# A change to a kernel

A Trainium2 kernel in raw Bass. Each change is traced through the code before it is run; then its result is given, and at the end why.

## The inputs

From the reference program:

~~~python
kernel_name = 'mk_seq_preln_d1_jaxref_r4_cf9b87'
~~~

The reference program's inputs, by name, type and shape:

~~~text
L0_attn_input_tensor: float32 [4, 1024, 256]
L0_attn_ln_gamma: float32 [256]
L0_attn_ln_beta: float32 [256]
L0_attn_W_in: float32 [256, 1160]
L0_attn_b_in: float32 [1160]
L0_attn_A_log: float32 [8]
L0_attn_D_skip: float32 [8]
L0_attn_dt_bias: float32 [8]
L0_attn_W_out: float32 [512, 256]
L0_attn_b_out: float32 [256]
L0_ffn_Wr: float32 [8, 256]
L0_ffn_br: float32 [8]
L0_ffn_Wl1: float32 [8, 256, 1024]
L0_ffn_bl1: float32 [8, 1024]
L0_ffn_Wl2: float32 [8, 512, 256]
L0_ffn_bl2: float32 [8, 256]
L0_ffn_biases_N: float32 [8]
~~~

## The kernel

This version passes the check below. Parts that the changes do not touch are left out, as marked.

~~~python
from contextlib import ExitStack
import concourse.bass as bass
from concourse import mybir
# ... lines 4 to 9 stand in the diff
AX_X = mybir.AxisListType.X
P = 128
D = 256
DK = D // P
INNER = 512
FB = INNER // P
HEADS = 8
HD = INNER // HEADS
STATE = 64
PROJ = 2 * INNER + 2 * STATE + HEADS
# ... lines 20 to 22 left out
CPS = SEQ // P
GC = 4
GT_ = GC * P
EPS = 1e-5
NE = 8
HID = 512
TOPK = 2
CHOICES = TOPK * CHUNKS
TILES = (TOPK * TOKENS + NE * (P - 1)) // P + 1
EB = 2 * HID + D
# ... lines 33 to 40 stand in the diff
    def did(self, ins):
        self.n += 1
        ins.then_inc(self.sem, 1)
        return self.n
    def wait(self, n=None):
        n = self.n if n is None else n
        self.eng.wait_ge(self.sem, self.per_round * self.r + (self.base + n) if self.per_round else self.base + n)
    def link(self, ins):
# ... lines 49 to 55 stand in the diff
            return c.enter_context(nc.sbuf_tensor(name, shape, dt))
        consts = {
            "ident": sb("ident", [P, P]), "le": sb("le", [P, P]), "gt": sb("gt", [P, P]),
# ... lines 59 to 68 stand in the diff
            "gather": sb("gather", [P, TPAD], U32), "scatter": sb("scatter", [P, TILES], U32),
# ... lines 70 to 80 stand in the diff
        return ctx.enter_context(nc.semaphore(name))
# ... lines 82 to 93 stand in the diff
    bouts = sb("bouts", [P, D])
    scratch, scratched = sb("scratch", [1, 2]), sem("scratched")
    xi, xr = sb("xi", [P, 2, GC, D]), sb("xr", [P, 2, GC, D])
    x1, u0 = sb("x1", [P, GC, D]), sb("u0", [P, GC, D])
# ... lines 98 to 113 stand in the diff
    st3, mv3, ve3, rs3 = sb("st3", [P, 6]), sb("mv3", [P, 2]), sb("ve3", [P, 1]), sb("rs3", [P, 1])
# ... lines 115 to 122 stand in the diff
    a_full, a_free, bd_ready, sp_ready, a_ready, sil_ready = (
        sem(n) for n in ("a_full", "a_free", "bd_ready", "sp_ready", "a_ready", "sil_ready"))
    segr_ready, seg_full, l_ready, g_full, gm_ready, m_ready = (
        sem(n) for n in ("segr_ready", "seg_full", "l_ready", "g_full", "gm_ready", "m_ready"))
    x_full, xs_ready, dtx_ready, wx_ready, dxs_ready = (
        sem(n) for n in ("x_full", "xs_ready", "dtx_ready", "wx_ready", "dxs_ready"))
    n_full, st_ready, yi_full, ye_full, y_ready, yt_full, gate_ready, o_full, xp_ready = (
        sem(n) for n in ("n_full", "st_ready", "yi_full", "ye_full", "y_ready", "yt_full", "gate_ready", "o_full",
                         "xp_ready"))
    stats3, rstd3, xf_ready, xft_full, xft_ready, sc_full, sc_ready = (
        sem(n) for n in ("stats3", "rstd3", "xf_ready", "xft_full", "xft_ready", "sc_full", "sc_ready"))
    dve_did, act_did, pool_did = sem("dve_did"), sem("act_did"), sem("pool_did")
    xg_dram = x.rearrange("(g c p) d -> g p c d", p=P, c=GC)
    zero_rows = out[TOKENS:TOKENS + P, :]
    NLOADS = 13
    def par(c):
        return c % 2
    def gpar(c):
        return (c // GC) % 2, c % GC
    def cnt(s, c):
        return s * CPS + (c + 1)
    def gcnt(s, g, per=1):
        return s * (2 * per) + per * (g + 1)
    block = ctx.enter_context(nc.Block())
    @block.sync
    def _(sp):
        def load_x(g_dram, half_):
            sp.dma_start(xi[:, half_], g_dram).then_inc(x_in[half_], 16)
# ... lines 151 to 166 stand in the diff
                    g = c // GC
                    sp.wait_ge(xr_ready, gcnt(s, g))
                    load_x(xg_dram[bass.ds(2 * s + (g + 2), 1)].rearrange("a p c d -> (a p) c d"), g)
                if 1 <= c <= CPS:
                    n = c - 1
                    sp.wait_ge(xp_ready, cnt(s, n))
                    sp.dma_start(out[bass.ds(s * SEQ + n * P, P), :], xp[:, par(n)]) \
                        .then_inc(xp_stored[par(n)], 16)
                    sp.wait_ge(xf_ready, cnt(s, n))
                    sp.dma_start(xf_dram[bass.ds(s * SEQ + n * P, P), :], xf[:, par(n)]) \
                        .then_inc(xf_stored[par(n)], 16)
        with sp.Fori(0, BATCH - 1) as s:
            body(s, False)
        body(BATCH - 1, True)
        for k in range(2):
# ... lines 182 to 188 stand in the diff
        pool.memset(wx[:, 0, 0:D], 0.0).then_inc(cleared, 1)
        for t, v in ((ident, 0.0), (le, 1.0), (gt, 1.0), (lt, 1.0), (ones, 1.0), (half, -0.5)):
            steps0.did(pool.memset(t[:], v))
        steps0.wait()
        for t, op, base, mult, step, fill in ((ident, ALU.not_equal, 0, 1, -1, 1.0), (le, ALU.is_ge, 0, -1, 1, 0.0),
                                              (gt, ALU.is_gt, 0, 1, -1, 0.0), (lt, ALU.is_gt, 0, -1, 1, 0.0)):
# ... lines 195 to 197 left out
        def rstd(dst, src, n, ready, value, done):
            pool.wait_ge(ready, value)
            pool.tensor_tensor(dst, src, half[:, 0:n], ALU.pow).then_inc(done, 1)
        def residual(s, g, steps, a, b):
            h = g % 2
            pool.wait_ge(x1_ready, gcnt(s, g))
            steps.link(pool.tensor_tensor(xr[:, h, a:b], xi[:, h, a:b], x1[:, a:b], ALU.add))
            ins = pool.tensor_tensor(xr[:, h, a:b], xr[:, h, a:b],
                                     bouts[:].unsqueeze(1).to_broadcast([P, b - a, D]), ALU.add)
            if b == GC:
                ins.then_inc(xr_ready, 1)
        def segment(s, n):
            h, k = gpar(n)
# ... lines 211 to 219 stand in the diff
            return t.unsqueeze(2).to_broadcast([P, HEADS, HD])
        def scaled(s, n):
            h, k = gpar(n)
            pool.wait_ge(xs_ready, cnt(s, n))
            pool.tensor_tensor(heads(dtx[:, par(n)]), heads(xs[:, par(n)]), per_head(dt[:, h, k]), ALU.mult) \
# ... lines 225 to 227 left out
            pool.wait_ge(a_free, gcnt(s, n // GC - 1, RING) + (GROUP_PRODUCTS.index("cum") + 3))
            pool.wait_ge(dtx_ready, cnt(s, n))
# ... lines 230 to 232 left out
        steps = Steps(pool, pool_did)
        rstd(rs1[:], ve1[:], GC, stats1, 1, rstd1)
        pool.wait_ge(c_load, 16 * NLOADS)
# ... lines 236 to 238 left out
        pool.wait_ge(c_const, 16)
        scaled(0, 0)
        def body(s, nxt):
            steps = Steps(pool, pool_did, base=1, per_round=POOL_LINKS, r=s)
            for c in range(CPS + 1):
                ahead = c < CPS - 1 or (nxt and c == CPS - 1)
                g = c // GC + 1
# ... lines 246 to 258 stand in the diff
        with pool.Fori(0, BATCH - 1) as s:
            body(s, True)
        body(BATCH - 1, False)
    @block.scalar
    def _(act):
        act.sem_inc(a_free, 2)
        act.sem_inc(xft_ready, 1)
        act.sem_inc(sc_ready, 1)
        for k in range(2):
            act.sem_inc(xp_stored[k], 16)
            act.sem_inc(xf_stored[k], 16)
        act.wait_ge(c_load, 16 * NLOADS)
# ... lines 271 to 276 stand in the diff
                if what not in parts:
                    continue
                src = pa[k % 2]
                if what != "bd":
# ... lines 281 to 287 stand in the diff
                    act.activation(spa[:], bd[:, h, :, STATE:], ACT.Abs).then_inc(act_did, 1)
                    act.activation(spr[:], bd[:, h, :, STATE:], ACT.Relu).then_inc(a_free, 1)
                    act.wait_ge(act_did, gcnt(s, g - 1, 2) + 2)
# ... lines 291 to 299 stand in the diff
                        .then_inc(a_free, 1)
                else:
                    f = int(what[1])
                    act.wait_ge(sil_ready, gcnt(s, g - 1, FB) + (f + 1))
                    act.activation(zh[:, f % 2], src[:], ACT.Identity, bias=bzh[:, f:f + 1], scale=0.5)
                    act.activation(th[:, f % 2], src[:], ACT.Tanh, bias=bzh[:, f:f + 1], scale=0.5) \
                        .then_inc(a_free, 1)
        def decay(s, n):
            act.wait_ge(seg_full, cnt(s, n))
# ... lines 309 to 314 stand in the diff
                .then_inc(xft_ready, 1)
            act.wait_ge(sc_full, cnt(s, n))
            act.activation(scores[:, bass.ds(s * CPS + n, 1)], ps[1][:, 0:NE].unsqueeze(1), ACT.Identity) \
                .then_inc(sc_ready, 1)
        group(0, 0, GROUP_PRODUCTS)
# ... lines 320 to 332 stand in the diff
            body(s, True)
        body(BATCH - 1, False)
    @block.vector
    def _(dve):
# ... lines 337 to 339 left out
        dve.wait_ge(nega_ready, 1)
        dve.wait_ge(masks, 10)
# ... lines 342 to 349 left out
        def normalise(dst, src, mv, rs, done):
            for k in range(GC):
                ins = dve.tensor_scalar(dst[:, k], src[:, k], mv[:, k, 0:1], rs[:, k:k + 1], ALU.subtract, ALU.mult)
            ins.then_inc(done, 1)
# ... lines 354 to 356 left out
        def first_norm(s, g, steps):
            dve.wait_ge(rstd1, gcnt(s, g))
            if not (isinstance(s, int) and 2 * s + g == 0):
                dve.wait_ge(xr_ready, gcnt(s, g - 1))
            normalise(x1, xi[:, g % 2], mv1, rs1, x1_ready)
            dve.wait_ge(x1_ready, gcnt(s, g))
            stats(x1, ve2, mv2, steps, stats2)
        def second_norm(s, g):
            dve.wait_ge(rstd2, gcnt(s, g))
# ... lines 366 to 377 stand in the diff
            dve.tensor_tensor(bd[:, g % 2], pa[0][:, 0:n].rearrange("p (c n) -> p c n", c=GC),
                              bdts[:].unsqueeze(1).to_broadcast([P, GC, STATE + HEADS]), ALU.add).then_inc(bd_ready, 1)
        def silu(s, g):
            for f in range(FB):
                dve.wait_ge(a_free, gcnt(s, g - 1, RING) + (GROUP_PRODUCTS.index(f"z{f}") + 3))
                dve.scalar_tensor_tensor(sil[:, g % 2, f], th[:, f % 2], 1.0, zh[:, f % 2], ALU.add, ALU.mult) \
                    .then_inc(sil_ready, 1)
# ... lines 385 to 393 stand in the diff
                              gm[:, par(n)].unsqueeze(1).to_broadcast([P, HEADS, P]), ALU.mult).then_inc(m_ready, 1)
        def state(s, n, steps):
            h, k = gpar(n)
            dve.wait_ge(n_full, s * (CPS - 1) + (n + 1))
            if n == 0:
                dve.tensor_copy(hst[:, 1], pg[0:STATE, :]).then_inc(st_ready, 1)
# ... lines 400 to 402 left out
            steps.link(dve.tensor_tensor(new.rearrange("p (h d) -> p h d", h=HEADS),
                                         hst[:, par(n)].rearrange("p (h d) -> p h d", h=HEADS),
                                         ex[0:STATE, h, 2, k].unsqueeze(2).to_broadcast([STATE, HEADS, HD]), ALU.mult))
            dve.tensor_tensor(new, new, pg[0:STATE, :], ALU.add).then_inc(st_ready, 1)
        def gate(s, n):
# ... lines 408 to 415 stand in the diff
            dve.wait_ge(o_full, cnt(s, n))
            dve.wait_ge(xp_stored[par(n)], s * (8 * CPS) + 16 * (n // 2 + 1))
            dve.tensor_tensor(xp[:, par(n)], po[:, 0:D], xr[:, h, k], ALU.add).then_inc(xp_ready, 1)
            dve.wait_ge(xp_ready, cnt(s, n))
            a = steps.did(dve.bn_stats(st3[:], xp[:, par(n)]))
# ... lines 421 to 424 left out
        def last_norm(s, n):
            dve.wait_ge(rstd3, cnt(s, n))
            dve.wait_ge(xf_stored[par(n)], s * (8 * CPS) + 16 * (n // 2 + 1))
            dve.tensor_scalar(xf[:, par(n)], xp[:, par(n)], mv3[:, 0:1], rs3[:], ALU.subtract, ALU.mult) \
                .then_inc(xf_ready, 1)
        def output(s, n, steps):
            h, k = gpar(n)
            dve.wait_ge(yi_full, cnt(s, n))
            dve.wait_ge(dxs_ready, cnt(s, n))
            yy = y[:, par(n)]
            if n:
                dve.wait_ge(ye_full, s * (CPS - 1) + n)
                steps.link(dve.tensor_tensor(yy.rearrange("p (h d) -> p h d", h=HEADS),
                                             po[:].rearrange("p (h d) -> p h d", h=HEADS),
                                             ex[:, h, 0, k].unsqueeze(2).to_broadcast([P, HEADS, HD]), ALU.mult))
                steps.link(dve.tensor_tensor(yy, py[:], yy, ALU.add))
                dve.tensor_tensor(yy, yy, dxs[:, par(n)], ALU.add).then_inc(y_ready, 1)
# ... lines 442 to 456 stand in the diff
            steps = Steps(dve, dve_did, base=base, per_round=per_round, r=s)
            for c in range(CPS):
# ... lines 459 to 525 stand in the diff
                    for j, m in enumerate((le, gt, ones)):
                        ins = pe.matmul(dst[:, j * n:(j + 1) * n], m[:], aa[:, h].rearrange("p c n -> p (c n)"),
                                        start=True, stop=True)
# ... lines 529 to 562 stand in the diff
            pe.wait_ge(gm_ready, cnt(s, n))
            pe.matmul(pg[0:STATE, :], bd[:, h, k, 0:STATE], wx[:, par(n)], start=True, stop=True).then_inc(n_full, 1)
        def transposed(s, n):
            pe.wait_ge(y_ready, cnt(s, n))
            for f in range(FB):
                ins = pe.transpose(py[:, f * P:(f + 1) * P], y[:, par(n), f * P:(f + 1) * P], ident[:])
            ins.then_inc(yt_full, 1)
# ... lines 570 to 577 stand in the diff
            pe.wait_ge(dtx_ready, cnt(s, n))
            for hh in range(HEADS):
                ins = pe.matmul(py[:, hh * HD:(hh + 1) * HD], lm[:, par(n), hh], dtx[:, par(n), hh * HD:(hh + 1) * HD],
                                start=True, stop=True)
            ins.then_inc(yi_full, 1)
        def across(s, n):
            h, k = gpar(n)
            pe.wait_ge(st_ready, s * (CPS - 1) + n)
            pe.wait_ge(xp_ready, cnt(s, n - 1))
            pe.matmul(po[:], ct[:, h, k * P:(k + 1) * P], hst[:, par(n)], start=True, stop=True).then_inc(ye_full, 1)
        def turn_xf(s, n, exps):
            pe.wait_ge(xf_ready, cnt(s, n))
            pe.wait_ge(l_ready, cnt(s, exps))
            pe.wait_ge(sc_ready, s * CPS + (n + 1))
            for d in range(DK):
                ins = pe.transpose(ps[0][:, d * P:(d + 1) * P], xf[:, par(n), d * P:(d + 1) * P], ident[:])
            ins.then_inc(xft_full, 1)
        def router(s, n):
            pe.wait_ge(xft_ready, s * CPS + (n + 2))
            for d in range(DK):
                ins = pe.matmul(ps[1][:, 0:NE], xft[:, par(n), d], wrs[:, d], start=d == 0, stop=d == DK - 1)
            ins.then_inc(sc_full, 1)
# ... lines 600 to 602 left out
        def body(s, nxt):
            for c in range(CPS):
                ahead = c < CPS - 1 or nxt
# ... lines 606 to 609 left out
                if ahead:
                    inner_x(s, c + 1)
                    scores_cb(s, c + 1)
                if c:
                    out_proj(s, c - 1)
# ... lines 615 to 625 stand in the diff
            out_proj(s, CPS - 1)
            turn_xf(s, CPS - 2, CPS if nxt else CPS - 1)
            router(s, CPS - 2)
            turn_xf(s, CPS - 1, CPS if nxt else CPS - 1)
            router(s, CPS - 1)
# ... lines 631 to 638 stand in the diff
        return ctx.enter_context(nc.semaphore(name))
    lt, ones = consts["lt"], consts["ones"]
    te = [P, CHUNKS, NE]
# ... lines 642 to 650 left out
    before = [sb("before0", te), sb("before1", te)]
# ... lines 652 to 663 left out
    hot_r = sb("hot_r", [P, RINGS, P])
    named = sb("named", [P, 2, TILES])
    empty, dest = sb("empty", [P, TILES]), sb("dest", [P, TILES])
# ... lines 667 to 674 stand in the diff
    @block.sync
    def _(sp):
# ... lines 677 to 689 stand in the diff
                                        (iota_r[:], [[1, P]], 0, 0), (iota_t[:], [[1, TILES]], 0, 0),
                                        (token1[:], [[0, TOPK], [P, CHUNKS]], 1, 1), (spare[:], [[0, 1]], TOKENS + 1, 1)):
            pool.iota(t, pattern=pattern, base=start, channel_multiplier=mult,
                      allow_small_or_imprecise_dtypes=True).then_inc(iotas, 1)
        pool.memset(tab["gather"][:, TILES:], 0)
        pool.memset(tab["expert"][:, TILES:], 0).then_inc(iotas, 1)
        pool.wait_ge(iotas, 7)
        pool.wait_ge(tf_ready, 1)
        pool.tensor_tensor(hot_t[:, :, 0], hot_t[:, :, 0],
                           token1[:].rearrange("p k c -> p (k c)").unsqueeze(2).to_broadcast([P, CHOICES, TILES]),
                           ALU.mult).then_inc(id_ready, 1)
    @block.scalar
    def _(act):
        act.wait_ge(e_in, 1)
        act.activation(wts[:], wts[:], ACT.Exp).then_inc(e_out, 1)
    @block.vector
    def _(dve):
        steps = Steps(dve, did)
# ... lines 708 to 712 left out
        dve.wait_ge(b_in, 16)
# ... lines 714 to 717 left out
        dve.tensor_copy(eb3[:, 2], eb_rest[:]).then_inc(b_out, 1)
        dve.wait_ge(rows_in, 32)
        do(dve.tensor_tensor(scores[:], scores[:], per_expert(brs), ALU.add))
        do(dve.tensor_reduce(top[:], scores[:], AX_X, ALU.max))
        dve.tensor_tensor(wts[:], scores[:], per_chunk(top[:]), ALU.subtract).then_inc(e_in, 1)
        do(dve.tensor_tensor(biased[:], scores[:], per_expert(bns), ALU.add))
        dve.wait_ge(iotas, 7)
# ... lines 725 to 732 left out
        dve.tensor_tensor(chosen[:], pick[:, 0], pick[:, 1], ALU.add).then_inc(chosen_ready, 1)
        dve.wait_ge(e_out, 1)
# ... lines 735 to 743 left out
        dve.wait_ge(counted, 1)
        do(dve.tensor_copy(before[0][:], pt[:, 0:CHUNKS * NE].rearrange("p (c e) -> p c e", e=NE)))
        src, far = 0, 1
        while far < CHUNKS:
# ... lines 748 to 750 left out
            src, far = 1 - src, 2 * far
# ... lines 752 to 779 left out
        dve.tensor_tensor(hot_t[:, :, 1], hot_t[:, :, 0],
                          val[:].rearrange("p k c -> p (k c)").unsqueeze(2).to_broadcast([P, CHOICES, TILES]),
                          ALU.mult).then_inc(tf_ready, 1)
# ... lines 783 to 799 left out
    def _(pe):
        flat = chosen[:].rearrange("p c e -> p (c e)")
        pe.wait_ge(chosen_ready, 1)
        pe.matmul(pr[:, 0:CHUNKS * NE], lt[:], flat, start=True, stop=True)
        pe.matmul(pt[:, 0:CHUNKS * NE], ones[:], flat, start=True, stop=True).then_inc(counted, 1)
# ... lines 805 to 810 left out
def experts(nc, ctx, consts, tab, w1s, w2s, b3, xf_dram, out):
    def sb(name, shape, dt=F32):
        return ctx.enter_context(nc.sbuf_tensor(name, shape, dt))
    def sem(name):
        return ctx.enter_context(nc.semaphore(name))
    def bank(name):
        return ctx.enter_context(nc.psum_tensor(name, [P, 512], F32))
# ... lines 818 to 831 left out
        sem(n) for n in ("start", "ig_ready", "gathered_", "xt_full", "xt_ready", "e_a_full", "h_full", "tanh_ready", "hh_ready",
                         "ht_full", "ht_ready", "y_full", "wt_ready", "yw_ready", "is_ready", "ones_ready",
                         "sg_ready"))
# ... lines 835 to 871 left out
    def _(act):
# ... lines 873 to 876 left out
        def tanh(i, j):
            act.wait_ge(a_full, UNROLL * i + (j + 1))
            act.activation(tg[:, j % 2], pa_[j % 2][:], ACT.Tanh, scale=0.5).then_inc(tanh_ready, 1)
        def ht_copy(i, j):
            act.wait_ge(ht_full, UNROLL * i + (j + 1))
            act.activation(ht[:, j % 2].rearrange("p f t -> p (f t)"), pht[:], ACT.Identity).then_inc(ht_ready, 1)
# ... lines 883 to 896 left out
    def _(dve):
        dve.memset(ones3[:], 1.0).then_inc(ones_ready, 1)
        def swiglu(i, j):
            b = j % 2
            dve.wait_ge(tanh_ready, UNROLL * i + (j + 1))
            dve.scalar_tensor_tensor(sg[:, b], tg[:, b], 1.0, pa_[b][:], ALU.add, ALU.mult).then_inc(sg_ready, 1)
            dve.wait_ge(sg_ready, UNROLL * i + (j + 1))
            dve.wait_ge(h_full, UNROLL * i + (j + 1))
            dve.scalar_tensor_tensor(hh[:, b], sg[:, b], 0.5, pb_[b][:], ALU.mult, ALU.mult).then_inc(hh_ready, 1)
        def weigh(i, j):
            b = j % 2
            dve.tensor_copy(wt[:, b:b + 1], tab["weight"][:, bass.ds(UNROLL * i + j, 1)]).then_inc(wt_ready, 1)
# ... lines 909 to 912 left out
            dve.tensor_scalar(yw[:, b], pyy[:, 0:D], wt[:, b:b + 1], None, ALU.mult).then_inc(yw_ready, 1)
# ... lines 914 to 924 left out
    def _(pe):
        pe.sem_inc(xt_full, 1)
        pe.wait_ge(ones_ready, 1)
        def transpose_x(i, j, guard=True):
# ... lines 929 to 932 left out
            for d in range(DK):
                ins = pe.transpose(pxt[:, d * P:(d + 1) * P], xg[:, k, d * P:(d + 1) * P], ident[:])
            ins.then_inc(xt_full, 1)
        def expert(i, j):
            return pe.value_load(tab["expert"][0:1, bass.ds(UNROLL * i + j, 1)], min_val=0, max_val=NE - 1)
        def up(i, j, half, guard=True):
# ... lines 939 to 943 left out
            dst = (pa_[b], pb_[b])[half]
            pe.matmul(dst[:], ones3[:], b3[:, bass.ds(e * EB + half * HID, HID)], start=True, stop=False)
            for d in range(DK):
                ins = pe.matmul(dst[:], xt[:, b, d],
                                w1s[:, bass.ds(e, 1), d, half * HID:(half + 1) * HID]
                                .rearrange("p a n -> p (a n)"), start=False, stop=d == DK - 1)
            ins.then_inc((a_full, h_full)[half], 1)
        def transpose_h(i, j):
# ... lines 952 to 955 left out
            for f in range(FB):
                ins = pe.transpose(pht[:, f * P:(f + 1) * P], hh[:, b, f * P:(f + 1) * P], ident[:])
            ins.then_inc(ht_full, 1)
        def down(i, j):
# ... lines 960 to 965 left out
            for f in range(FB):
                ins = pe.matmul(pyy[:, 0:D], ht[:, b, f], w2s[:, bass.ds(e, 1), f].rearrange("p a n -> p (a n)"),
                                start=False, stop=f == FB - 1)
            ins.then_inc(y_full, 1)
# ... lines 970 to 988 left out
def kernel(**inputs):
# ... lines 990 to 996 left out
    b_in, w_in = arr("attn_b_in"), arr("attn_W_in")
    n_b = 2 * INNER
    w_in = np.concatenate([w_in[:, :n_b], w_in[:, n_b + STATE:n_b + 2 * STATE], w_in[:, n_b:n_b + STATE],
                           w_in[:, n_b + 2 * STATE:]], axis=1)
    laid = {
        "x": arr("attn_input_tensor").reshape(TOKENS, D),
# ... lines 1003 to 1009 stand in the diff
        "dtb": arr("attn_dt_bias").reshape(1, HEADS), "bout": arr("attn_b_out").reshape(1, D),
        "wr": blocks(arr("ffn_Wr").T), "br": arr("ffn_br").reshape(1, NE), "bn": arr("ffn_biases_N").reshape(1, NE),
        "w1": arr("ffn_Wl1").reshape(NE, DK, P, 2 * HID).transpose(2, 0, 1, 3),
        "w2": arr("ffn_Wl2").reshape(NE, FB, P, D).transpose(2, 0, 1, 3),
        "eb": np.concatenate([arr("ffn_bl1"), arr("ffn_bl2")], axis=1).reshape(P, NE * EB // P),
# ... lines 1015 to 1020 left out
    build(nc, out=out, **aps)
    r = run_bass_kernel_spmd(nc, [{"in_" + k: v for k, v in laid.items()}], core_ids=[0])
    return r.results[0]["out_rows"][:TOKENS].reshape(BATCH, SEQ, D)
~~~

## The check

Each version is built for the chip and then run in the instruction-level simulator with its race detector on. The run must end, and the outputs must be finite and agree with the reference within bounds. A version can fail by a data race, a semaphore race, a deadlock, NaN or inf, wrong values, a read of memory that it has not written, or a refusal by the build. The simulator fills memory that was never written with NaN and refuses most reads of bytes that still belong to an earlier tile.

## Change 1, to the kernel above

~~~diff
--- before.py
+++ after.py
@@ -4,6 +4,7 @@
 ALU = mybir.AluOpType
 ACT = mybir.ActivationFunctionType
 F32 = mybir.dt.float32
+F32R = mybir.dt.float32r
 BF16 = mybir.dt.bfloat16
 I32 = mybir.dt.int32
 U32 = mybir.dt.uint32
@@ -33,8 +34,8 @@
 UNROLL = 4
 AHEAD = 3
 TPAD = TILES + AHEAD + 1
-RING = 10
-GROUP_PRODUCTS = ["u0", "u1", "bd", "bt", "ct", "cum", "z0", "z1", "z2", "z3"]
+GROUP_PRODUCTS = ["u0", "u1", "bd", "cb", "cum", "z0", "z1", "z2", "z3"]
+RING = len(GROUP_PRODUCTS)
 class Steps:
     def __init__(self, eng, sem, base=0, per_round=0, r=0):
         self.eng, self.sem, self.base, self.per_round, self.r, self.n = eng, sem, base, per_round, r, 0
@@ -49,7 +50,11 @@
         self.wait(self.did(ins))
 def wait_here(eng, scratch):
     eng.tensor_tensor(scratch[:, 0:1], scratch[:, 1:2], scratch[:, 1:2], ALU.add)
-def build(nc, x, win, wout, gam, bet, bz, bbc, bx, bdt, alog, dskip, dtb, bout, wr, br, bn, w1, w2, eb, out):
+def split_matmul(pe, dst, lhs, rhs, start, stop):
+    pe.matmul(dst, lhs[1], rhs[0], start=start, stop=False)
+    pe.matmul(dst, lhs[0], rhs[1], start=False, stop=False)
+    return pe.matmul(dst, lhs[0], rhs[0], start=False, stop=stop)
+def build(nc, x, win, wout, gam, bet, bz, bcb, bx, bdt, alog, dskip, dtb, bout, wr, br, bn, w1, w2, eb, out):
     xf_dram = nc.dram_tensor("xf_dram", (TOKENS, D), F32, kind="Internal").ap()
     with ExitStack() as ctx:
         def sb(name, shape, dt=F32, c=ctx):
@@ -59,10 +64,10 @@
             "lt": sb("lt", [P, P]), "ones": sb("ones", [P, P]), "half": sb("half", [P, 8]),
         }
         scores = sb("scores", [P, CHUNKS, NE])
+        with ExitStack() as c:
+            mamba(nc, c, consts, scores, xf_dram, x, win, wout, gam, bet, bz, bcb, bx, bdt, alog, dskip, dtb,
+                  bout, wr, out)
         w1s = sb("w1s", [P, NE, DK, 2 * HID])
-        with ExitStack() as c:
-            mamba(nc, c, consts, scores, w1s, xf_dram, x, win, wout, gam, bet, bz, bbc, bx, bdt, alog, dskip, dtb,
-                  bout, wr, w1, out)
         w2s = sb("w2s", [P, NE, FB, D])
         b3 = sb("b3", [3, NE * EB], BF16)
         tab = {
@@ -70,11 +75,11 @@
             "weight": sb("weight", [P, TILES]), "expert": sb("expert", [1, TPAD], I32),
         }
         with ExitStack() as c:
-            route(nc, c, consts, scores, tab, w2s, b3, w2, eb, br, bn)
+            route(nc, c, consts, scores, tab, w1s, w2s, b3, w1, w2, eb, br, bn)
         with ExitStack() as c:
             experts(nc, c, consts, tab, w1s, w2s, b3, xf_dram, out)
-def mamba(nc, ctx, consts, scores, w1s, xf_dram, x, win, wout, gam, bet, bz, bbc, bx, bdt, alog, dskip, dtb, bout,
-          wr, w1, out):
+def mamba(nc, ctx, consts, scores, xf_dram, x, win, wout, gam, bet, bz, bcb, bx, bdt, alog, dskip, dtb, bout,
+          wr, out):
     def sb(name, shape, dt=F32):
         return ctx.enter_context(nc.sbuf_tensor(name, shape, dt))
     def sem(name):
@@ -82,12 +87,13 @@
     def bank(name):
         return ctx.enter_context(nc.psum_tensor(name, [P, 512], F32))
     ident, le, gt, lt, ones, half = (consts[k] for k in ("ident", "le", "gt", "lt", "ones", "half"))
-    wins = sb("wins", [P, DK, PROJ])
-    wouts = sb("wouts", [P, FB, D])
+    winp = [sb(f"win_{n}", [P, DK, PROJ], F32R) for n in ("high", "low")]
+    woutp = [sb(f"wout_{n}", [P, FB, D], F32R) for n in ("high", "low")]
+    gtr = sb("gtr", [P, P], F32R)
     wrs = sb("wrs", [P, DK, NE])
     gams, bets = sb("gams", [P, DK]), sb("bets", [P, DK])
     bzs, bzh = sb("bzs", [P, FB]), sb("bzh", [P, FB])
-    bbcs = sb("bbcs", [STATE, 2])
+    bcbs = sb("bcbs", [2 * STATE, 1])
     bxs = sb("bxs", [P, INNER])
     bdts, dtbs = sb("bdts", [P, STATE + HEADS]), sb("dtbs", [P, HEADS])
     alogs, nega, dsk = sb("alogs", [P, HEADS]), sb("nega", [P, HEADS]), sb("dsk", [P, HEADS])
@@ -98,16 +104,21 @@
     st = sb("st", [P, GC, 6])
     mv1, mv2 = sb("mv1", [P, GC, 2]), sb("mv2", [P, GC, 2])
     ve1, ve2, rs1, rs2 = (sb(n, [P, GC]) for n in ("ve1", "ve2", "rs1", "rs2"))
-    ut = sb("ut", [P, 2, DK, GT_])
+    ut = sb("ut", [P, DK, GT_])
+    utp = [sb(f"ut_{n}", [P, 2, DK, GT_], F32R) for n in ("high", "low")]
     zh, th = sb("zh", [P, 2, GT_]), sb("th", [P, 2, GT_])
     sil = sb("sil", [P, 2, FB, GT_])
     bt, ct = sb("bt", [STATE, 2, GT_]), sb("ct", [STATE, 2, GT_])
     bd = sb("bd", [P, 2, GC, STATE + HEADS])
     spa, spe, spl, spr = (sb(n, [P, GC, HEADS]) for n in ("spa", "spe", "spl", "spr"))
     dt, aa = sb("dt", [P, 2, GC, HEADS]), sb("aa", [P, 2, GC, HEADS])
+    aap = [sb(f"aa_{n}", [P, 2, GC, HEADS], F32R) for n in ("high", "low")]
     ex = sb("ex", [P, 2, 3, GC, HEADS])
-    xs, dtx, wx, dxs, y, gT = (sb(n, [P, 2, INNER]) for n in ("xs", "dtx", "wx", "dxs", "y", "gT"))
-    segr, lm = sb("segr", [P, 2, HEADS, P]), sb("lm", [P, 2, HEADS, P])
+    xs, dtx, wx, dxs, y = (sb(n, [P, 2, INNER]) for n in ("xs", "dtx", "wx", "dxs", "y"))
+    gT = sb("gT", [P, INNER])
+    gTp = [sb(f"gT_{n}", [P, 2, INNER], F32R) for n in ("high", "low")]
+    segr = [sb(f"segr_{n}", [P, HEADS, P], F32R) for n in ("high", "low")]
+    lm = sb("lm", [P, 2, HEADS, P])
     gm = sb("gm", [P, 2, P])
     hst = sb("hst", [STATE, 2, INNER])
     xp, xf, xft = sb("xp", [P, 2, D]), sb("xf", [P, 2, D]), sb("xft", [P, 2, DK, P])
@@ -115,8 +126,14 @@
     pa = [bank("pa0"), bank("pa1")]
     ps = [bank("ps0"), bank("ps1")]
     px, pg, py, po = bank("px"), bank("pg"), bank("py"), bank("po")
-    c_const, c_load, c_w1, masks = sem("c_const"), sem("c_load"), sem("c_w1"), sem("masks")
-    cleared, nega_ready = sem("cleared"), sem("nega_ready")
+    raw = sil[:].rearrange("p a f t -> p (a f t)")
+    win_raw = raw[:, 0:DK * PROJ].rearrange("p (d n) -> p d n", d=DK)
+    wout_raw = raw[:, DK * PROJ:DK * PROJ + FB * D].rearrange("p (f n) -> p f n", f=FB)
+    c_const, c_load, masks = sem("c_const"), sem("c_load"), sem("masks")
+    cleared, nega_ready, high_ready, parts_ready = (
+        sem(n) for n in ("cleared", "nega_ready", "high_ready", "parts_ready"))
+    ut_ready, uh_ready, ul_ready, ah_ready, gt_ready, gh_ready = (
+        sem(n) for n in ("ut_ready", "uh_ready", "ul_ready", "ah_ready", "gt_ready", "gh_ready"))
     x_in, xp_stored, xf_stored = ([sem(f"{n}{k}") for k in range(2)] for n in ("x_in", "xp_stored", "xf_stored"))
     stats1, rstd1, x1_ready, xr_ready, stats2, rstd2, u0_ready = (
         sem(n) for n in ("stats1", "rstd1", "x1_ready", "xr_ready", "stats2", "rstd2", "u0_ready"))
@@ -151,16 +168,14 @@
         def row(a):
             return a.partition_broadcast(P)
         load_x(xg_dram[0], 0)
-        for dst, src in ((gams[:], gam), (bets[:], bet), (wins[:, :, 0:PROJ], win), (bzs[:], bz), (bbcs[:], bbc),
+        for dst, src in ((gams[:], gam), (bets[:], bet), (win_raw, win), (bzs[:], bz), (bcbs[:], bcb),
                          (bdts[:], row(bdt[0])), (dtbs[:], row(dtb[0])), (bxs[:], row(bx[0])),
                          (alogs[:], row(alog[0])), (dsk[:], row(dskip[0])), (bouts[:], row(bout[0])),
-                         (wrs[:], wr), (wouts[:], wout)):
+                         (wrs[:], wr), (wout_raw, wout)):
             sp.dma_start(dst, src).then_inc(c_load, 16)
         load_x(xg_dram[1], 1)
         sp.wait_ge(cleared, 1)
         sp.dma_start(zero_rows, wx[:, 0, 0:D]).then_inc(c_const, 16)
-        for e in range(NE):
-            sp.dma_start(w1s[:, e], w1[:, e]).then_inc(c_w1, 16)
         def body(s, last):
             for c in range(CPS + 2):
                 if c % GC == 0 and c < CPS and not last:
@@ -182,7 +197,6 @@
             sp.wait_ge(xp_stored[k], 16 * (CHUNKS // 2 + 1))
             sp.wait_ge(xf_stored[k], 16 * (CHUNKS // 2 + 1))
         sp.wait_ge(c_const, 16)
-        sp.wait_ge(c_w1, 16 * NE)
     @block.gpsimd
     def _(pool):
         steps0 = Steps(pool, masks)
@@ -211,9 +225,11 @@
             pool.wait_ge(a_ready, gcnt(s, n // GC))
             if n:
                 pool.wait_ge(seg_full, cnt(s, n - 1))
-            pool.tensor_tensor(segr[:, par(n)], le[:].unsqueeze(1).to_broadcast([P, HEADS, P]),
-                               aa[:, h, k].unsqueeze(2).to_broadcast([P, HEADS, P]), ALU.mult) \
-                .then_inc(segr_ready, 1)
+            for part in range(2):
+                ins = pool.tensor_tensor(segr[part][:], le[:].unsqueeze(1).to_broadcast([P, HEADS, P]),
+                                         aap[part][:, h, k].bitcast(F32).unsqueeze(2).to_broadcast([P, HEADS, P]),
+                                         ALU.mult)
+            ins.then_inc(segr_ready, 1)
         def heads(t):
             return t.rearrange("p (h d) -> p h d", h=HEADS)
         def per_head(t):
@@ -246,13 +262,14 @@
                 prepares = c < CPS and (g == 1 or nxt)
                 if ahead:
                     segment(s, c + 1)
+                if prepares and c % GC == 1:
+                    rstd(rs2[:], ve2[:], GC, stats2, gcnt(s, g), rstd2)
+                if ahead:
                     scaled(s, c + 1)
                 if prepares and c % GC == 0:
                     rstd(rs1[:], ve1[:], GC, stats1, gcnt(s, g), rstd1)
                 if c:
                     rstd(rs3[:], ve3[:], 1, stats3, cnt(s, c - 1), rstd3)
-                if prepares and c % GC == 0:
-                    rstd(rs2[:], ve2[:], GC, stats2, gcnt(s, g), rstd2)
                 if prepares and c % GC in (1, 2):
                     a = 2 * (c % GC - 1)
                     residual(s, g, steps, a, a + 2)
@@ -271,6 +288,10 @@
         act.mul(bzh[:], bzs[:], 0.5).then_inc(act_did, 1)
         act.activation(nega[:], alogs[:], ACT.Exp).then_inc(nega_ready, 1)
         act.wait_ge(act_did, 1)
+        act.activation(winp[0][:], win_raw, ACT.Identity).then_inc(high_ready, 1)
+        act.activation(woutp[0][:], wout_raw, ACT.Identity).then_inc(high_ready, 1)
+        act.wait_ge(masks, 10)
+        act.activation(gtr[:], gt[:], ACT.Identity).then_inc(high_ready, 1)
         def group(s, g, parts):
             h = g % 2
             for k, what in enumerate(GROUP_PRODUCTS):
@@ -281,7 +302,9 @@
                     act.wait_ge(a_full, gcnt(s, g - 1, RING) + (k + 1))
                 if what in ("u0", "u1"):
                     d = int(what[1])
-                    act.activation(ut[:, h, d], src[:], ACT.Identity, bias=bets[:, d:d + 1],
+                    act.activation(ut[:, d], src[:], ACT.Identity, bias=bets[:, d:d + 1],
+                                   scale=gams[:, d:d + 1])
+                    act.activation(utp[0][:, h, d], src[:], ACT.Identity, bias=bets[:, d:d + 1],
                                    scale=gams[:, d:d + 1]).then_inc(a_free, 1)
                 elif what == "bd":
                     act.wait_ge(bd_ready, gcnt(s, g))
@@ -291,9 +314,9 @@
                     act.activation(spe[:], spa[:], ACT.Exp, scale=-1.0).then_inc(act_did, 1)
                     act.wait_ge(act_did, gcnt(s, g - 1, 2) + 3)
                     act.activation(spl[:], spe[:], ACT.Ln, bias=1.0).then_inc(sp_ready, 1)
-                elif what in ("bt", "ct"):
-                    j = int(what == "ct")
-                    act.activation((bt, ct)[j][:, h], src[0:STATE, :], ACT.Identity, bias=bbcs[:, j:j + 1]) \
+                elif what == "cb":
+                    act.activation(ct[:, h], src[0:STATE, :], ACT.Identity, bias=bcbs[0:STATE])
+                    act.activation(bt[:, h], src[STATE:2 * STATE, :], ACT.Identity, bias=bcbs[STATE:2 * STATE]) \
                         .then_inc(a_free, 1)
                 elif what == "cum":
                     act.activation(ex[:, h].rearrange("p a c n -> p (a c n)"), src[:, 0:3 * GC * HEADS], ACT.Exp) \
@@ -309,6 +332,9 @@
             act.activation(lm[:, par(n), 0:4], ps[0][:].rearrange("p (h i) -> p h i", h=4), ACT.Exp)
             act.activation(lm[:, par(n), 4:8], ps[1][:].rearrange("p (h i) -> p h i", h=4), ACT.Exp) \
                 .then_inc(l_ready, 1)
+        def gate_high(s, n):
+            act.wait_ge(gt_ready, cnt(s, n))
+            act.activation(gTp[0][:, par(n)], gT[:], ACT.Identity).then_inc(gh_ready, 1)
         def router(s, n):
             act.wait_ge(xft_full, cnt(s, n))
             act.activation(xft[:, par(n)].rearrange("p d t -> p (d t)"), ps[0][:, 0:D], ACT.Identity) \
@@ -320,13 +346,18 @@
         decay(0, 0)
         def body(s, nxt):
             for c in range(CPS):
+                g, k = c // GC + 1, c % GC
+                if c:
+                    gate_high(s, c - 1)
                 if c < CPS - 1 or nxt:
                     decay(s, c + 1)
+                if k == 1 and (g == 1 or nxt):
+                    group(s, g, ["u0", "u1"])
                 if c >= 2:
                     router(s, c - 2)
-                g, k = c // GC + 1, c % GC
                 if g == 1 or nxt:
                     group(s, g, STAGES[k])
+            gate_high(s, CPS - 1)
             router(s, CPS - 2)
             router(s, CPS - 1)
         with act.Fori(0, BATCH - 1) as s:
@@ -366,12 +397,19 @@
             if not (isinstance(s, int) and 2 * s + g == 0):
                 dve.wait_ge(a_full, gcnt(s, g - 2, RING) + 2)
             normalise(u0, x1, mv2, rs2, u0_ready)
+        def low_u(s, g):
+            for d in range(DK):
+                dve.wait_ge(a_free, gcnt(s, g - 1, RING) + (d + 3))
+                dve.tensor_tensor(utp[1][:, g % 2, d], ut[:, d], utp[0][:, g % 2, d].bitcast(F32), ALU.subtract) \
+                    .then_inc(ul_ready, 1)
         def steps_dt(s, g, steps):
             h = g % 2
             dve.wait_ge(sp_ready, gcnt(s, g))
             steps.link(dve.tensor_tensor(dt[:, h], spr[:], spl[:], ALU.add))
-            dve.scalar_tensor_tensor(aa[:, h], dt[:, h], -1.0, nega[:].unsqueeze(1).to_broadcast([P, GC, HEADS]),
-                                     ALU.mult, ALU.mult).then_inc(a_ready, 1)
+            steps.link(dve.scalar_tensor_tensor(aa[:, h], dt[:, h], -1.0,
+                                                nega[:].unsqueeze(1).to_broadcast([P, GC, HEADS]), ALU.mult, ALU.mult))
+            steps.link(dve.tensor_copy(aap[0][:, h], aa[:, h]))
+            dve.tensor_tensor(aap[1][:, h], aa[:, h], aap[0][:, h].bitcast(F32), ALU.subtract).then_inc(a_ready, 1)
         def by_token(s, g):
             n = GC * (STATE + HEADS)
             dve.wait_ge(a_full, gcnt(s, g - 1, RING) + (GROUP_PRODUCTS.index("bd") + 1))
@@ -385,9 +423,10 @@
         def inner_x(s, n):
             dve.wait_ge(x_full, cnt(s, n))
             dve.tensor_tensor(xs[:, par(n)], px[:], bxs[:], ALU.add).then_inc(xs_ready, 1)
-        def mixing(s, n):
+        def masked(s, n):
             dve.wait_ge(g_full, cnt(s, n))
             dve.tensor_tensor(gm[:, par(n)], pg[:, 0:P], le[:], ALU.mult).then_inc(gm_ready, 1)
+        def mixing(s, n):
             dve.wait_ge(gm_ready, cnt(s, n))
             dve.wait_ge(l_ready, cnt(s, n))
             dve.tensor_tensor(lm[:, par(n)], lm[:, par(n)],
@@ -408,8 +447,13 @@
             h, k = gpar(n)
             dve.wait_ge(yt_full, cnt(s, n))
             dve.wait_ge(sil_ready, gcnt(s, n // GC, FB) + 2)
-            dve.tensor_tensor(gT[:, par(n)].rearrange("p (f t) -> p f t", f=FB),
+            dve.tensor_tensor(gT[:].rearrange("p (f t) -> p f t", f=FB),
                               py[:].rearrange("p (f t) -> p f t", f=FB), sil[:, h, :, k * P:(k + 1) * P], ALU.mult) \
+                .then_inc(gt_ready, 1)
+        def gate_low(s, n):
+            dve.wait_ge(gh_ready, cnt(s, n))
+            dve.wait_ge(gt_ready, cnt(s, n))
+            dve.tensor_tensor(gTp[1][:, par(n)], gT[:], gTp[0][:, par(n)].bitcast(F32), ALU.subtract) \
                 .then_inc(gate_ready, 1)
         def residual(s, n, steps):
             h, k = gpar(n)
@@ -442,15 +486,20 @@
             else:
                 dve.tensor_tensor(yy, py[:], dxs[:, par(n)], ALU.add).then_inc(y_ready, 1)
         steps = Steps(dve, dve_did)
+        dve.wait_ge(high_ready, 2)
+        dve.tensor_tensor(winp[1][:], win_raw, winp[0][:].bitcast(F32), ALU.subtract).then_inc(parts_ready, 1)
+        dve.tensor_tensor(woutp[1][:], wout_raw, woutp[0][:].bitcast(F32), ALU.subtract).then_inc(parts_ready, 1)
         first_stats(0, 0, steps)
         first_norm(0, 0, steps)
         second_norm(0, 0)
-        dve.wait_ge(c_load, 16 * NLOADS)
+        low_u(0, 0)
+        dve.wait_ge(parts_ready, 2)
         steps.link(dve.tensor_tensor(bdts[:, STATE:], bdts[:, STATE:], dtbs[:], ALU.add))
         by_token(0, 0)
         steps_dt(0, 0, steps)
         silu(0, 0)
         inner_x(0, 0)
+        masked(0, 0)
         mixing(0, 0)
         base = steps.n
         def body(s, nxt, per_round):
@@ -459,67 +508,74 @@
                 ahead = c < CPS - 1 or nxt
                 g, k = c // GC + 1, c % GC
                 prepares = g == 1 or nxt
+                if c:
+                    gate(s, c - 1)
                 if c < CPS - 1:
                     state(s, c, steps)
                 if c:
-                    gate(s, c - 1)
+                    gate_low(s, c - 1)
                 if prepares and k == 1:
                     second_norm(s, g)
                 if ahead:
                     inner_x(s, c + 1)
+                    masked(s, c + 1)
                 if prepares and k == 0:
                     first_stats(s, g, steps)
                 if prepares and k == 2:
                     steps_dt(s, g, steps)
                 if c:
                     residual(s, c - 1, steps)
+                if prepares and k == 1:
+                    low_u(s, g)
                 output(s, c, steps)
                 if c:
                     last_norm(s, c - 1)
+                if ahead:
+                    mixing(s, c + 1)
                 if prepares and k == 0:
                     first_norm(s, g, steps)
-                if ahead:
-                    mixing(s, c + 1)
                 if prepares and k == 1:
                     by_token(s, g)
                 if prepares and k == 3:
                     silu(s, g)
             gate(s, CPS - 1)
+            gate_low(s, CPS - 1)
             residual(s, CPS - 1, steps)
             last_norm(s, CPS - 1)
             return steps.n
-        DVE_STEPS = 2 * (4 * GC + 1) + (CPS - 2) + 2 * CPS + 2 * (CPS - 1)
+        DVE_STEPS = 2 * (4 * GC + 3) + (CPS - 2) + 2 * CPS + 2 * (CPS - 1)
         with dve.Fori(0, BATCH - 1) as s:
             assert body(s, True, DVE_STEPS) == DVE_STEPS
         body(BATCH - 1, False, DVE_STEPS)
     @block.tensor
     def _(pe):
         pe.wait_ge(masks, 10)
-        pe.wait_ge(c_load, 16 * NLOADS)
+        pe.wait_ge(high_ready, 3)
+        pe.wait_ge(parts_ready, 2)
         def group(s, g, parts):
             h = g % 2
             for k, what in enumerate(GROUP_PRODUCTS):
                 if what not in parts:
                     continue
                 dst = pa[k % 2]
-                pe.wait_ge(a_free, gcnt(s, g - 1, RING) + (k + 1))
+                pe.wait_ge(a_free, gcnt(s, g - 1, RING) + max(k + 1, 2))
                 if what in ("u0", "u1"):
                     d = int(what[1])
                     pe.wait_ge(u0_ready, gcnt(s, g))
                     for c in range(GC):
                         ins = pe.transpose(dst[:, c * P:(c + 1) * P], u0[:, c, d * P:(d + 1) * P], ident[:])
                 elif what == "bd":
-                    pe.wait_ge(a_free, gcnt(s, g - 1, RING) + 4)
+                    pe.wait_ge(ul_ready, gcnt(s, g, 2))
                     n0 = STATE + HEADS
                     for c in range(GC):
                         for d in range(DK):
-                            ins = pe.matmul(dst[:, c * n0:(c + 1) * n0], ut[:, h, d, c * P:(c + 1) * P],
-                                            wins[:, d, PROJ - n0:PROJ], start=d == 0, stop=d == DK - 1)
-                elif what in ("bt", "ct"):
-                    j = 2 * INNER + STATE * int(what == "bt")
+                            ins = split_matmul(pe, dst[:, c * n0:(c + 1) * n0],
+                                               [u[:, h, d, c * P:(c + 1) * P] for u in utp],
+                                               [w[:, d, PROJ - n0:PROJ] for w in winp], d == 0, d == DK - 1)
+                elif what == "cb":
                     for d in range(DK):
-                        ins = pe.matmul(dst[0:STATE, :], wins[:, d, j:j + STATE], ut[:, h, d], start=d == 0,
-                                        stop=d == DK - 1)
+                        ins = split_matmul(pe, dst[:], [w[:, d, 2 * INNER:2 * INNER + 2 * STATE] for w in winp],
+                                           [u[:, h, d] for u in utp], d == 0, d == DK - 1)
                 elif what == "cum":
                     pe.wait_ge(a_ready, gcnt(s, g))
                     n = GC * HEADS
@@ -529,34 +585,35 @@
                 else:
                     f = int(what[1])
                     for d in range(DK):
-                        ins = pe.matmul(dst[:], wins[:, d, f * P:(f + 1) * P], ut[:, h, d], start=d == 0,
-                                        stop=d == DK - 1)
+                        ins = split_matmul(pe, dst[:], [w[:, d, f * P:(f + 1) * P] for w in winp],
+                                           [u[:, h, d] for u in utp], d == 0, d == DK - 1)
                 ins.then_inc(a_full, 1)
         def inner_x(s, n):
             h, k = gpar(n)
             if n:
                 pe.wait_ge(xs_ready, cnt(s, n - 1))
             for d in range(DK):
-                ins = pe.matmul(px[:], ut[:, h, d, k * P:(k + 1) * P], wins[:, d, INNER:2 * INNER], start=d == 0,
-                                stop=d == DK - 1)
+                ins = split_matmul(pe, px[:], [u[:, h, d, k * P:(k + 1) * P] for u in utp],
+                                   [w[:, d, INNER:2 * INNER] for w in winp], d == 0, d == DK - 1)
             ins.then_inc(x_full, 1)
         def scores_cb(s, n):
             h, k = gpar(n)
-            pe.wait_ge(a_free, gcnt(s, n // GC - 1, RING) + (GROUP_PRODUCTS.index("ct") + 3))
+            pe.wait_ge(segr_ready, cnt(s, n))
+            if n:
+                pe.wait_ge(xft_ready, s * CPS + (max(n - 3, 0) + 1))
+                pe.wait_ge(sc_ready, s * CPS + (max(n - 3, 0) + 1))
+            for j in range(2):
+                for part in (1, 0):
+                    ins = pe.matmul(ps[j][:], gtr[:], segr[part][:, 4 * j:4 * j + 4].rearrange("p h i -> p (h i)"),
+                                    start=part == 1, stop=part == 0)
+            ins.then_inc(seg_full, 1)
+            pe.wait_ge(a_free, gcnt(s, n // GC - 1, RING) + (GROUP_PRODUCTS.index("cb") + 3))
             if n == CPS:
                 pe.wait_ge(gm_ready, cnt(s, n - 1))
             elif n:
                 pe.wait_ge(st_ready, s * (CPS - 1) + n)
             pe.matmul(pg[:, 0:P], bt[:, h, k * P:(k + 1) * P], ct[:, h, k * P:(k + 1) * P], start=True, stop=True) \
                 .then_inc(g_full, 1)
-            pe.wait_ge(segr_ready, cnt(s, n))
-            if n:
-                pe.wait_ge(xft_ready, s * CPS + (max(n - 3, 0) + 1))
-                pe.wait_ge(sc_ready, s * CPS + (max(n - 3, 0) + 1))
-            for j in range(2):
-                ins = pe.matmul(ps[j][:], gt[:], segr[:, par(n), 4 * j:4 * j + 4].rearrange("p h i -> p (h i)"),
-                                start=True, stop=True)
-            ins.then_inc(seg_full, 1)
         def new_state(s, n):
             h, k = gpar(n)
             pe.wait_ge(wx_ready, cnt(s, n))
@@ -570,8 +627,8 @@
         def out_proj(s, n):
             pe.wait_ge(gate_ready, cnt(s, n))
             for f in range(FB):
-                ins = pe.matmul(po[:, 0:D], gT[:, par(n), f * P:(f + 1) * P], wouts[:, f], start=f == 0,
-                                stop=f == FB - 1)
+                ins = split_matmul(pe, po[:, 0:D], [g[:, par(n), f * P:(f + 1) * P] for g in gTp],
+                                   [w[:, f] for w in woutp], f == 0, f == FB - 1)
             ins.then_inc(o_full, 1)
         def within(s, n):
             pe.wait_ge(m_ready, cnt(s, n))
@@ -615,11 +672,13 @@
                 if c >= 2:
                     turn_xf(s, c - 2, c + 1 if ahead else c)
                 within(s, c)
+                g, k = c // GC + 1, c % GC
+                if k == 1 and (g == 1 or nxt):
+                    group(s, g, ["u0", "u1"])
                 if c:
                     across(s, c)
                 if c >= 2:
                     router(s, c - 2)
-                g, k = c // GC + 1, c % GC
                 if g == 1 or nxt:
                     group(s, g, STAGES[k])
             transposed(s, CPS - 1)
@@ -631,8 +690,8 @@
         with pe.Fori(0, BATCH - 1) as s:
             body(s, True)
         body(BATCH - 1, False)
-STAGES = [[], ["u0", "u1", "bd"], ["bt", "ct", "cum"], ["z0", "z1", "z2", "z3"]]
-def route(nc, ctx, consts, scores, tab, w2s, b3, w2, eb, br, bn):
+STAGES = [[], ["bd"], ["cb", "cum"], ["z0", "z1", "z2", "z3"]]
+def route(nc, ctx, consts, scores, tab, w1s, w2s, b3, w1, w2, eb, br, bn):
     def sb(name, shape, dt=F32):
         return ctx.enter_context(nc.sbuf_tensor(name, shape, dt))
     def sem(name):
@@ -667,8 +726,8 @@
     ex_t, ex_f = sb("ex_t", [1, TILES, NE]), sb("ex_f", [1, TILES])
     pr = ctx.enter_context(nc.psum_tensor("pr", [P, 512], F32))
     pt = ctx.enter_context(nc.psum_tensor("pt", [P, 512], F32))
-    rows_in, loaded, w2_in, b_in, b_out, iotas, e_in, e_out, chosen_ready, counted = (
-        sem(n) for n in ("rows_in", "r_loaded", "w2_in", "b_in", "b_out", "iotas", "e_in", "e_out", "chosen_ready", "counted"))
+    rows_in, loaded, w_in, b_in, b_out, iotas, e_in, e_out, chosen_ready, counted = (
+        sem(n) for n in ("rows_in", "r_loaded", "w_in", "b_in", "b_out", "iotas", "e_in", "e_out", "chosen_ready", "counted"))
     onehot, tabled, did, w_ready, id_ready, tf_ready = (
         sem(n) for n in ("onehot", "tabled", "route_did", "w_ready", "id_ready", "tf_ready"))
     block = ctx.enter_context(nc.Block())
@@ -677,13 +736,14 @@
         sp.dma_start(brs[:], br[0].partition_broadcast(P)).then_inc(rows_in, 16)
         sp.dma_start(bns[:], bn[0].partition_broadcast(P)).then_inc(rows_in, 16)
         sp.dma_start(ebs[:], eb).then_inc(b_in, 16)
+        for e in range(NE):
+            sp.dma_start(w1s[:, e], w1[:, e]).then_inc(w_in, 16)
+            sp.dma_start(w2s[:, e], w2[:, e]).then_inc(w_in, 16)
         sp.wait_ge(b_out, 1)
         for k in range(3):
             sp.dma_start(b3[k:k + 1, :], eb3[:, k]).then_inc(loaded, 16)
-        for e in range(NE):
-            sp.dma_start(w2s[:, e], w2[:, e]).then_inc(w2_in, 16)
         sp.wait_ge(loaded, 16 * 3)
-        sp.wait_ge(w2_in, 16 * NE)
+        sp.wait_ge(w_in, 16 * 2 * NE)
     @block.gpsimd
     def _(pool):
         for t, pattern, start, mult in ((order[:], [[-1, NE]], NE, 0), (iota_k[:], [[P, CHUNKS]], 0, 0),
@@ -1003,7 +1063,7 @@
         "win": blocks(w_in), "wout": blocks(arr("attn_W_out")),
         "gam": arr("attn_ln_gamma").reshape(DK, P).T, "bet": arr("attn_ln_beta").reshape(DK, P).T,
         "bz": b_in[:INNER].reshape(FB, P).T,
-        "bbc": b_in[n_b:n_b + 2 * STATE].reshape(2, STATE).T,
+        "bcb": np.concatenate([b_in[n_b + STATE:n_b + 2 * STATE], b_in[n_b:n_b + STATE]]).reshape(2 * STATE, 1),
         "bx": b_in[INNER:n_b].reshape(1, INNER),
         "bdt": np.concatenate([b_in[n_b:n_b + STATE], b_in[PROJ - HEADS:]]).reshape(1, -1),
         "alog": arr("attn_A_log").reshape(1, HEADS), "dskip": arr("attn_D_skip").reshape(1, HEADS),
~~~

### Trace

**Step 1. The hunks in order.**
- Header: adds `F32R`. `GROUP_PRODUCTS` drops from ten to nine names (`cb` replaces `bt`, `ct`), and `RING` = 9.
- `split_matmul`: three accumulating products per logical product.
- Allocation: `w1s` moves after the mamba scope, and its load moves to `route`; `c_w1` goes and `w_in` replaces `w2_in`.
- SBUF: `winp`, `woutp`, `gtr`, `utp`, `aap`, `gTp` and `segr` are F32R. `ut`, `gT` and `segr` lose a parity, and `bcbs` replaces `bbcs`. Raw weights land in `sil`.
- New semaphores: `high_ready`, `parts_ready`, `ut_ready`, `uh_ready`, `ul_ready`, `ah_ready`, `gt_ready`, `gh_ready`.
- GpSimd: `segment` writes two parts, and `rstd` for `rs2` moves from trip k=0 to k=1.
- ScalarE: high parts, `cb` into `ct` and `bt`, `gate_high`, and u0/u1 ahead of `router`.
- VectorE: `low_u`, two more linked steps in `steps_dt`, `masked` split off `mixing`, `gate_low`, `gate` before `state`, `mixing` before `first_norm`.
- TensorE: ring wait `max(k + 1, 2)`, split products, and in `scores_cb` the ps half moves ahead of the pg half. `STAGES` changes.
- Host: `bcb` is stacked with C first.

**Step 2. The odd ring.** Banks come from `pa[k % 2]`, and `a_free` starts at 2. Product k of group g waits for 9g + max(k+1, 2). Within a group, k=5 waits for 9g+6, which is 2 plus the 9g+4 products through k=3, the last user of bank 1. At the seam, z3 (k=8) and the next u0 (k=0) both use pa0. For g=1, u0 waits for 11 = 2+9, so z3 is freed. For u1 the wait is again 11, and z2 is freed. `by_token` reads `pa[0]`, and `bd` is index 2, so the bank is right. Each product adds exactly one to `a_free`.

**Step 3. Raw weights inside `sil`.** DK*PROJ = 2*1160 = 2320 and FB*D = 1024, a total of 3344 of the 4096 floats. The first overwrite is `silu(0, 0)` on VectorE. It follows `dve.wait_ge(high_ready, 2)`, for ScalarE's reads, and `dve.wait_ge(parts_ready, 2)`, for VectorE's own. TensorE waits for `high_ready` 3 and `parts_ready` 2. Removing VectorE's `c_load` wait leaves `bdts` covered, because `high_ready` follows ScalarE's `act.wait_ge(c_load, 16 * NLOADS)`.

**Step 4. `cb` and the columns.** The host places C at 2*INNER and B after it, so rows 0–63 of the product are C and go to `ct`, and rows 64–127 are B and go to `bt`. `bcb` has the same order, and each bias slice starts at its source's partition. In `split_matmul` only the first product of d=0 carries `start`. The `bd` subgroups run one after another in disjoint columns, so clearing bits between them loses nothing.

**Step 5. Single copies.** `ut` of group g+1 is written after `a_full` for its transposes. TensorE reached those after its group g `bd`, which waits for `ul_ready` at 2(g+1). `gT` for chunk n is written by VectorE after `gate_low(n-1)`, whose `gh_ready` wait covers ScalarE's read. `gTp[0]` for n follows `gt_ready(n)`, then `yt_full(n)`, and TensorE had issued `out_proj(n-2)` before that transpose. For `segr`, `pool.wait_ge(seg_full, cnt(s, n - 1))` guards the one copy.

**Step 6. Does the new order deadlock at k=1, c=1?** VectorE: `gate(0)` needs `yt_full`, `state(1)` needs `n_full`, and `gate_low(0)` needs ScalarE's first act of the trip. `second_norm` needs `rstd2`, which GpSimd issues after `segment(2)`. `masked(2)` needs `g_full`, which needs `segr_ready(2)` and `st_ready` 2; both are already reachable. `low_u` needs ScalarE's u0/u1, then TensorE's transposes, placed after `within(1)`, whose `m_ready` came from the previous trip. No ring of waits appears. `DVE_STEPS` gains two linked steps for each of two groups, and 4*GC+3 matches.

**Step 7. The moved ps half of `scores_cb`.** The old order waited for `st_ready` before both halves. The new one begins:
`pe.wait_ge(segr_ready, cnt(s, n))`, then for n>0 `xft_ready` and `sc_ready` at `s * CPS + (max(n - 3, 0) + 1)`, then `pe.matmul(ps[j][:], gtr[:], ...)`.
ScalarE reads the preceding ps contents in `decay(n-1)` and signals `l_ready`. Which wait puts `l_ready(n-1)` ahead of the write?

With CPS = 8 (`gcnt` has two groups of GC = 4 per sequence):
- n=5, c=4: `xft_ready` reaches 3 after ScalarE's copy for chunk 1 in trip 3, which follows `decay(4)`. Closed.
- n=3, c=2: TensorE's trip 1 `bd` waits for `ul_ready`. That needs ScalarE's u0/u1, issued after `decay(2)`. Closed.
- n=1, s=0: both router waits ask for 1, which `act.sem_inc(xft_ready, 1)` and `act.sem_inc(sc_ready, 1)` already supply. `segr_ready(1)` comes from GpSimd after `seg_full(0)`, and says nothing about `decay(0)`.

**Step 8. Other routes for n=1.** `inner_x(1)` waits for `xs_ready(0)`, which VectorE raises before `masked(0)` and `mixing(0)`. `new_state` waits for `gm_ready`, now raised by `masked`, again before `l_ready`. The old cover was `st_ready` 1, because `state(0)` runs after `mixing(0)`, which holds `dve.wait_ge(l_ready, cnt(s, n))`. That wait now stands after the ps matmuls. So ScalarE reading ps0/ps1 in `decay(0)` and TensorE writing them for chunk 1 are both released by `seg_full(0)`, with no edge between them.

**Step 9. n=2, c=1, in every sequence.** The waits are again only s*8+1. `within(0)` gives `l_ready(0)`, not `l_ready(1)`. `y_ready(0)` comes from `output(0)`, before `mixing(1)`. `gm_ready(1)` comes from `masked(1)`, also before it. `gate_high(0)` follows `decay(1)` on ScalarE, but TensorE meets its result in `out_proj(0)`, after `scores_cb(2)`. GpSimd's `rstd` for `rs2`, which would have waited on `first_norm`, now follows `segment(2)`. `decay(1)` is therefore unordered too. At the sequence seam, `turn_xf` with `exps` = CPS covers n=1 for later s.

The start of TensorE's trip (lines 606–609) and its prologue (600–602) are left out, as are parts of GpSimd's `scaled`. No printed line puts an `l_ready` wait in that path.

**Step 10. Remaining places.** `route` loads `w1s` and `w2s` together and waits for 16*2*NE = 256, with two DMAs per expert, which is consistent. Freed mamba space is reused only after that block ends. The F32R operands are written as F32R by their producers, and every split product fills 128 output partitions.

**Step 11. Weighing.** The ring, the aliases, the columns and the wait graph hold. The expected fault is the missing order between `decay` and the next ps matmuls for n=1 and n=2. GpSimd's long `segment` probably keeps them apart in time, so values would likely be right. By the Trainium skill's page on PSUM, ScalarE reads and TensorE writes of one bank and quadrant must be guarded by a semaphore, and here nothing guards them. A detector that follows ordering edges should report it first at chunk 1 of sequence 0. The forecast is a data race on ps0/ps1.

Verdict before the run: it fails with a data race (chance of passing: 14 in 100).

### Result

The version failed with a data race.

~~~text
PsumBankConflict: PSUM bank conflict (core 0): PE WRITE(ps0) and the earlier Activation READ(ps0) both use PSUM bank 2, partitions 0-31, and nothing orders them: the earlier instruction is Activation instruction #25 and engine PE is only synchronized with Activation instructions through #24.
Prior Instruction I-590 : ACT Activation wait:S[seg_full]>=1 out=[dt.float32@lm_set:[[2048, 128], [1, 512]]] in=[dt.float32@ps0_set:[[512, 128], [1, 512]], 0, 1, 0] func=ActivationFunctionType.Exp 
Current Instruction I-2136 :  PE Matmult wait:S[sc_ready]>=R[PE_tmp_2119] out=[dt.float32@ps0_set:[[512, 128], [1, 512]]] in=[dt.float32r@segr_low_set:[[1024, 128], [1, 512]], dt.float32r@gtr_set:[[128, 128], [1, 128]]] start_tensor_calc=True stop_tensor_calc=False tile_size=(128, 128) tile_position=(0, 0) 
~~~

## Trying a fix

Steps 7 and 8 found this fault for chunk 1. Activation #25, `decay(0)` reading ps0, waits only for `seg_full` 1, while PE knows ScalarE through #24. A repair must supply `l_ready` for chunk n-1 before the ps matmuls; in `scores_cb` that also closes step 9's chunk 2.

~~~diff
--- before.py
+++ after.py
@@ -601,4 +601,5 @@
             pe.wait_ge(segr_ready, cnt(s, n))
             if n:
+                pe.wait_ge(l_ready, cnt(s, n - 1))
                 pe.wait_ge(xft_ready, s * CPS + (max(n - 3, 0) + 1))
                 pe.wait_ge(sc_ready, s * CPS + (max(n - 3, 0) + 1))
~~~

`cnt(s, n - 1)` is reached only after both activations of `decay(n-1)`, so ps0 and ps1 have been read before either is overwritten. That decay depends on the previous ps product and earlier gates, not on the blocked one, so no new ring appears. The next `l_ready` increment follows the new `seg_full`, hence the wait. At the seam n=CPS asks for the last decay. The remaining risk is a hidden second race or the accuracy of the split products. Chance of passing: 83 in 100.

The patched version passed the check.

The patched version passed the whole check, on the simulator and not on a chip. That confirms the edge for chunk 1 of sequence 0. The wait cures the fault, since each ps product needs the previous `decay` finished, and where other waits already give that order it adds nothing. The race for chunk 2 was never reported, so its part of the cure rests on the code. No part of the change is given up, and the ps half still stands ahead of the pg half.

## Why change 1 failed

The deciding rule is the message's "nothing orders them". The Trainium skill's PSUM page also asks that a semaphore order the accesses of two engines to one bank and quadrant. Overlap on a chip raises `PSUM_COLLISION` with mostly wrong reads, so harm is possible there, depending on timing (not run).

The kernel before the change was protected by `st_ready` 1, which stood before both halves, because `state(0)` follows `mixing(0)` and its wait for `l_ready`.

The trace in hindsight. The forecast of a data race on ps0/ps1 was right, and steps 7 and 8 decided it.

The result settles chunk 1 of sequence 0. Its message shows ps0 only; ps1 is likely the same. Step 9's second case, n=2 against `decay(1)`, was not reached, and it rests partly on left-out lines, as the step says. The patched version covers it too, since the new wait then asks for 8s+2. Step 11's guess that timing would keep the values right is not run.

To carry over. When a block of matmuls is moved ahead of a semaphore wait, list every reader of its PSUM banks that the wait covered through another engine. Then test the remaining waits at the first trips, where initial `sem_inc` calls may already satisfy them.
